# Two transformer layers: linear attention, FP4 FFN, gated linear attention, routed FFN

A Trainium2 kernel in Tile, and a series of changes to it. Each change is traced through the code, then its result is given.

The kernel keeps the activations of 2,048 tokens in four SBUF tiles `x_row`, each holding 4 × 128 rows of `C` features plus a short tail that carries the row's number. The first layer runs linear attention while packed FP4 weights are unpacked between its tiles, then a gated FFN; the second runs chunked gated linear attention in `gla`. `route` ranks each batch's 1,024 scores and scatters the rows ranked below `TOPK` into the DRAM buffer `picked`; `ffn` loads them as `xs`, processes them and scatters them to `out` by the row number in column `C`, after `unpicked` has stored all rows of the batch. Matrix products go through two PSUM pools of four banks each, and phase pools such as `s1`, `s2` and `s34` open and close beside the long-lived ones. The tile framework derives all semaphores and slot reuse from the tiles that each instruction reads and writes.

## The inputs

The reference program's inputs, by name, type and shape:

~~~text
L0_attn_x: float32 [2, 1024, 512]
L0_attn_cos: float32 [1024, 32]
L0_attn_sin: float32 [1024, 32]
L0_attn_Wq: float32 [512, 512]
L0_attn_Wk: float32 [512, 512]
L0_attn_Wv: float32 [512, 512]
L0_attn_Wo: float32 [512, 512]
L0_ffn_gate_up_packed: int32 [2816, 64]
L0_ffn_gate_up_scales: float16 [4, 2816]
L0_ffn_down_packed: int32 [512, 176]
L0_ffn_down_scales: float16 [11, 512]
L1_attn_Wq: float32 [32, 512]
L1_attn_Wk: float32 [32, 512]
L1_attn_Wog: float32 [512, 512]
L1_attn_Wig: float32 [512, 512]
L1_attn_Wo: float32 [512, 512]
L1_attn_g_norm_w: float32 [512]
L1_ffn_router_weight: float32 [512]
L1_ffn_router_bias: float32 [1]
L1_ffn_w1: float32 [512, 2048]
L1_ffn_b1: float32 [2048]
L1_ffn_w2: float32 [2048, 512]
L1_ffn_b2: float32 [512]
~~~

## The kernel

This version passes the check below.

~~~python
from contextlib import ExitStack
import numpy as np
import concourse.bass as bass
import concourse.tile as tile
from concourse import mybir
from concourse._compat import with_exitstack
F32 = mybir.dt.float32
F32R = mybir.dt.float32r
F16 = mybir.dt.float16
BF16 = mybir.dt.bfloat16
I32 = mybir.dt.int32
AF = mybir.ActivationFunctionType
ALU = mybir.AluOpType
AX = mybir.AxisListType
PSUM = bass.MemoryType.PSUM
DRAM = bass.MemoryType.DRAM
P = 128
B, T, C = 2, 1024, 512
NB = 4
KC = C // P
I_FF = 1408
NI = I_FF // P
DFF = 2048
NF = DFF // P
TOPK = 512
ROW = C + 4
CH = 64
FG = 2 * NI
CODE = -(1 << 31) + 0x0E000000
UNIT = 2.0**14
def _constants():
    t = np.arange(P)
    tt, ii = t[:, None], t[None, :]
    same = (tt // CH) == (ii // CH)
    mid = (ii // CH) * CH + CH // 2 - 1
    e1 = np.where(same & (tt > mid) & (tt <= ii), 1.0, 0.0)
    e1 -= np.where(same & (tt > ii) & (tt <= mid), 1.0, 0.0)
    e2 = np.where(ii < CH, (tt > ii) & (tt < CH), (tt >= CH) & (tt <= ii)) * 1.0
    e3 = (tt <= ii) * 1.0
    parts = {
        "ident": np.eye(P),
        "cm": -np.concatenate([e1, -e1, e2, e3], axis=1),
        "suf": -1.0 * (tt > ii),
        "caus": same & (tt <= ii),
        "tril": ii < tt,
        "heads": np.concatenate([(tt // 32) == (ii // 32), (tt // 32) == np.arange(4)[None, :]], axis=1),
        "one": np.ones((P, 1)),
        "place": tt + P * np.arange(4 * NB)[None, :],
        "eps5": np.full((P, 1), 1e-5),
        "eps6": np.full((P, 1), 1e-6),
        "eps5q": np.full((P, 1), 1e-5 / 4),
    }
    at, n = {}, 0
    for name, a in parts.items():
        at[name] = (n, a.shape[1])
        n += a.shape[1]
    table = np.concatenate([np.asarray(a, np.float32) for a in parts.values()], axis=1)
    shift = (28 - 4 * (t % 8)).astype(np.int32)[:, None]
    return table, at, shift
_TABLE, _AT, _SHIFT = _constants()
@with_exitstack
def body(ctx: ExitStack, tc: tile.TileContext, a: dict, out: bass.AP):
    nc = tc.nc
    cpool = ctx.enter_context(tc.tile_pool(name="const", bufs=1))
    xpool = ctx.enter_context(tc.tile_pool(name="x", bufs=1))
    xtp = ctx.enter_context(tc.tile_pool(name="xT", bufs=3))
    wpool = ctx.enter_context(tc.tile_pool(name="w", bufs=1))
    sp = ctx.enter_context(tc.tile_pool(name="small", bufs=3))
    pmm = ctx.enter_context(tc.tile_pool(name="pmm", bufs=4, space=PSUM))
    pacc = ctx.enter_context(tc.tile_pool(name="pacc", bufs=4, space=PSUM))
    dram = ctx.enter_context(tc.tile_pool(name="dram", bufs=1, space=DRAM))
    def mm_bank(name):
        return pmm.tile([P, 512], F32, tag="mm", name=name)
    def acc_bank(name):
        return pacc.tile([P, 512], F32, tag="acc", name=name)
    table = cpool.tile([P, _TABLE.shape[1]], F32, name="table")
    nc.scalar.dma_start(out=table, in_=a["table"])
    def const(name):
        at, n = _AT[name]
        return table[:, at : at + n]
    ident = const("ident")
    wa0 = wpool.tile([P, 4, KC, C], F32, tag="A", name="wa0")
    Wq, Wk, Wv, Wo = (wa0[:, i] for i in range(4))
    x_row = [xpool.tile([P, 4, ROW], F32, tag=f"x{i}", name=f"x{i}") for i in range(NB)]
    x_t = [x[:, :, :C] for x in x_row]
    for blk in range(NB):
        nc.gpsimd.tensor_copy(
            x_row[blk][:, :, C:], const("place")[:, 4 * blk : 4 * blk + 4].unsqueeze(2).to_broadcast([P, 4, ROW - C])
        )
    def load_w(dst, name):
        nc.sync.dma_start(out=dst, in_=a[name].rearrange("(k p) o -> p k o", p=P))
    def load_xT(blk):
        t = xtp.tile([P, KC, 512], F32, tag="xT", name=f"x0T{blk}")
        nc.sync.dma_start(
            out=t, in_=a["xT"][:, blk * 512 : (blk + 1) * 512].rearrange("(k p) t -> p k t", p=P)
        )
        return t
    load_w(Wk, "WkT")
    xT = {0: load_xT(0)}
    load_w(Wv, "WvT")
    xT[1] = load_xT(1)
    load_w(Wq, "WqT")
    load_w(Wo, "WoT")
    for blk in range(NB):
        nc.scalar.dma_start(
            out=x_t[blk], in_=a["x"][blk * 512 : (blk + 1) * 512, :].rearrange("(c p) d -> p c d", p=P)
        )
    shift = cpool.tile([P, 1], I32, name="shift")
    nc.scalar.dma_start(out=shift, in_=a["shift"])
    gw = cpool.tile([P, KC], F32, name="gw")
    nc.scalar.dma_start(out=gw, in_=a["gw"])
    b1 = cpool.tile([P, NF], F32, name="b1")
    nc.scalar.dma_start(out=b1, in_=a["b1"])
    rw = cpool.tile([P, C], F32, name="rw")
    nc.scalar.dma_start(out=rw, in_=a["rw"].to_broadcast([P, C]))
    b2 = cpool.tile([P, C], F32, name="b2")
    nc.scalar.dma_start(out=b2, in_=a["b2"].to_broadcast([P, C]))
    rb = cpool.tile([P, 1], F32, name="rb")
    nc.scalar.dma_start(out=rb, in_=a["rb"].to_broadcast([P, 1]))
    wqk = cpool.tile([P, KC, 64], F32, name="wqk")
    nc.scalar.dma_start(out=wqk[:, :, 0:32], in_=a["W1qT"].rearrange("(k p) o -> p k o", p=P))
    nc.scalar.dma_start(out=wqk[:, :, 32:64], in_=a["W1kT"].rearrange("(k p) o -> p k o", p=P))
    def layernorm(x, mv, eps="eps5"):
        n = x.shape[1]
        rs = sp.tile([P, 4], F32, tag="rs", name="rs")
        nc.scalar.activation(rs[:, :n], mv[:, :, 1], AF.Sqrt, bias=const(eps))
        nc.vector.reciprocal(rs[:, :n], rs[:, :n])
        for i in range(n):
            nc.vector.tensor_scalar(x[:, i], x[:, i], mv[:, i, 0:1], rs[:, i : i + 1], ALU.subtract, ALU.mult)
    def row_stats(mv, x):
        st = sp.tile([P, 6], F32, tag="st", name="st")
        nc.vector.bn_stats(st, x)
        nc.vector.bn_aggr(mv, st)
    def transposed(x, name):
        pt = mm_bank(name)
        for k in range(KC):
            nc.tensor.transpose(pt[:, k * P : (k + 1) * P], x[:, k * P : (k + 1) * P], ident)
        return pt
    def transpose_block(blk, name):
        t = xtp.tile([P, KC, 512], F32, tag="xT", name=name)
        for i in range(4):
            pt = transposed(x_t[blk][:, i], f"{name}p")
            nc.scalar.copy(t[:, :, i * P : (i + 1) * P], pt.rearrange("p (k t) -> p k t", k=KC))
        return t
    def split_block(blk, name, pool):
        hi = xtp.tile([P, KC, 512], F32R, tag="xT", name=f"{name}h")
        lo = pool.tile([P, KC, 512], F32R, tag="lo", name=f"{name}l")
        for i in range(4):
            pt = transposed(x_t[blk][:, i], f"{name}p").rearrange("p (k t) -> p k t", k=KC)
            cut = slice(i * P, (i + 1) * P)
            nc.scalar.copy(hi[:, :, cut], pt)
            nc.vector.tensor_sub(lo[:, :, cut], pt, hi[:, :, cut].bitcast(F32))
        return hi, lo
    def project(ps, lhs, w, start=True, stop=True):
        for k in range(KC):
            nc.tensor.matmul(ps, lhs[:, k], w[:, k], start=start and k == 0, stop=stop and k == KC - 1)
    fp4 = ctx.enter_context(ExitStack())
    wfp4 = fp4.enter_context(tc.tile_pool(name="wfp4", bufs=1))
    wgu = wfp4.tile([P, KC, 2 * I_FF], F32R, name="wgu")
    wdn = wfp4.tile([P, NI, C], F32, name="wdn")
    gus = wfp4.tile([KC * FG, P], F16, name="gus")
    nc.scalar.dma_start(out=gus, in_=a["gus"].rearrange("k (f p) -> (k f) p", p=P))
    s1 = ctx.enter_context(ExitStack())
    wk = s1.enter_context(tc.tile_pool(name="s1", bufs=2))
    dq = s1.enter_context(tc.tile_pool(name="dq", bufs=2))
    def unpack(dst, packed, scales, n):
        pk = dq.tile([P, 704], I32, tag="pk", name="pk")[:, :n]
        src = bass.AP(packed.tensor, packed.offset, [packed.ap[0], (0, 8), packed.ap[1]])
        nc.sync.dma_start(out=pk, in_=src)
        nc.vector.tensor_scalar(pk, pk, shift, 3, ALU.logical_shift_left, ALU.arith_shift_right)
        nc.vector.tensor_scalar(pk, pk, CODE, None, ALU.bitwise_and)
        half = pk.bitcast(F16).rearrange("p (n two) -> p n two", two=2)[:, :, 1]
        if scales is None:
            nc.gpsimd.tensor_scalar(dst, half, UNIT, None, ALU.mult)
        else:
            sc = dq.tile([P, C], F16, tag="sc", name="sc")[:, :n]
            nc.sync.dma_start(out=sc, in_=scales.to_broadcast([P, n]))
            nc.vector.scalar_tensor_tensor(dst, half, UNIT, sc, ALU.mult, ALU.mult)
    def unpacking():
        n = 704
        for j in range(2 * I_FF // n):
            cut = slice(j * n, (j + 1) * n)
            for g in range(KC):
                yield wgu[:, g, cut], a["gu"][16 * g : 16 * (g + 1), cut], None, n
        for g in range(NI):
            yield wdn[:, g], a["dn"][16 * g : 16 * (g + 1), :], a["dns"][g : g + 1, :], C
    to_unpack = unpacking()
    def unpack_some(n):
        for _ in range(n):
            job = next(to_unpack, None)
            if job is not None:
                unpack(*job)
    def elu1(dst, ps):
        e = wk.tile([P, C], F32, tag="e", name="e")
        nc.vector.tensor_scalar_min(e, ps, 0.0)
        nc.scalar.activation(e, e, AF.Exp)
        nc.vector.scalar_tensor_tensor(dst, ps, 0.0, e, ALU.max, ALU.add)
    for b in range(B):
        kv = [acc_bank(f"kv{b}_{c}") for c in range(KC)]
        pending = None
        def add_kv(i, k, v):
            for c in range(KC):
                nc.tensor.matmul(
                    kv[c][:, : P + 1], k[:, c * P : (c + 1) * P], v[:, c], start=i == 0, stop=i == 7
                )
        for i in range(8):
            lhs = xT[2 * b + i // 4][:, :, (i % 4) * P : (i % 4 + 1) * P]
            kp, vp = mm_bank("kp"), mm_bank("vp")
            project(kp, lhs, Wk)
            project(vp, lhs, Wv)
            if pending is not None:
                add_kv(*pending)
            k = wk.tile([P, C], F32, tag="k", name="k")
            elu1(k, kp)
            v = wk.tile([P, KC, P + 1], F32, tag="v", name="v")
            nc.gpsimd.memset(v[:, :, P : P + 1], 1.0)
            nc.scalar.copy(v[:, :, :P], vp.rearrange("p (c e) -> p c e", c=KC))
            pending = (i, k, v)
            unpack_some(1)
        add_kv(*pending)
        kvm = wk.tile([P, KC, P + 4], F32, tag="kvm", name="kvm", bufs=1)
        heads = const("heads")
        for c in range(KC):
            nc.vector.tensor_mul(kvm[:, c, :P], kv[c][:, :P], heads[:, :P])
            nc.vector.tensor_scalar_mul(kvm[:, c, P:], heads[:, P:], kv[c][:, P : P + 1])
        for j in range(2):
            blk = 2 * b + j
            qT = []
            for c in range(KC):
                qp = mm_bank("qp")
                for k in range(KC):
                    nc.tensor.matmul(
                        qp, Wq[:, k, c * P : (c + 1) * P], xT[blk][:, k], start=k == 0, stop=k == KC - 1
                    )
                q = wk.tile([P, 512], F32, tag="q", name="q", bufs=4)
                elu1(q, qp)
                qT.append(q)
            if blk < 2:
                xT[blk + 2] = load_xT(blk + 2)
            mv = sp.tile([P, 4, 2], F32, tag="mv", name="mv")
            for i in range(4):
                oz = wk.tile([P, KC, 4, 32], F32, tag="oz", name="oz")
                for h in range(2):
                    num = mm_bank("num")[:, : 2 * (P + 4)].rearrange("p (c e) -> p c e", c=2)
                    for c in range(2):
                        nc.tensor.matmul(
                            num[:, c], qT[2 * h + c][:, i * P : (i + 1) * P], kvm[:, 2 * h + c], start=True, stop=True
                        )
                    z = sp.tile([P, 2, 4], F32, tag="z", name="z")
                    nc.vector.tensor_scalar_add(z, num[:, :, P:], 1e-6)
                    nc.vector.reciprocal(z, z)
                    nc.vector.tensor_mul(
                        oz[:, 2 * h : 2 * h + 2],
                        num[:, :, :P].rearrange("p c (h e) -> p c h e", h=4),
                        z.unsqueeze(3).to_broadcast([P, 2, 4, 32]),
                    )
                pt = transposed(oz.rearrange("p c h e -> p (c h e)"), "ozT")
                oT = wk.tile([P, KC, P], F32, tag="oT", name="oT")
                nc.scalar.copy(oT.rearrange("p k t -> p (k t)"), pt)
                ao = acc_bank("ao")
                project(ao, oT, Wo)
                x = x_t[blk][:, i]
                nc.vector.tensor_add(x, ao, x)
                row_stats(mv[:, i], x)
                unpack_some(1)
            layernorm(x_t[blk], mv)
    unpack_some(1000)
    s1.close()
    w1 = wpool.tile([P, KC, DFF], F32, tag="A", name="w1")
    nc.sync.dma_start(out=w1, in_=a["w1"].rearrange("(k p) f -> p k f", p=P))
    with tc.tile_pool(name="s2", bufs=2) as wk2:
        sg = wk2.tile([KC * FG, P], F32, name="sg", bufs=1)
        nc.vector.tensor_copy(sg, gus)
        pg = mm_bank("pg")
        nc.tensor.transpose(pg[:, : KC * FG], sg, ident[: KC * FG, : KC * FG])
        scale = wk2.tile([P, KC * FG], F32, name="scale", bufs=1)
        nc.scalar.copy(scale, pg[:, : KC * FG])
        def scaled_sum(f, parts, name):
            acc = wk2.tile([P, 512], F32, tag=name, name=name)
            for k in range(KC):
                ps = mm_bank(f"{name}p")
                for x in parts:
                    nc.tensor.matmul(
                        ps, wgu[:, k, f * P : (f + 1) * P], x[:, k], start=x is parts[0], stop=x is parts[1]
                    )
                s = scale[:, k * FG + f : k * FG + f + 1]
                if k == 0:
                    nc.scalar.activation(acc, ps, AF.Copy, scale=s)
                else:
                    nc.vector.scalar_tensor_tensor(acc, ps, s, acc, ALU.mult, ALU.add)
            return acc
        for blk in range(NB):
            parts = split_block(blk, "x1T", wk2)
            yp = [acc_bank(f"yp{i}") for i in range(4)]
            pending = None
            def add_y(f, h, part):
                for i in part:
                    nc.tensor.matmul(yp[i], h[:, i * P : (i + 1) * P], wdn[:, f], start=f == 0, stop=f == NI - 1)
            for f in range(NI):
                gate = scaled_sum(f, parts, "gate")
                if pending is not None:
                    add_y(*pending, (0, 1))
                up = scaled_sum(NI + f, parts, "up")
                if pending is not None:
                    add_y(*pending, (2, 3))
                g = wk2.tile([P, 512], F32, tag="g", name="g")
                nc.scalar.activation(g, gate, AF.Silu)
                h = wk2.tile([P, 512], F32, tag="h2", name="h", bufs=3)
                nc.vector.tensor_mul(h, up, g)
                pending = (f, h)
            add_y(*pending, range(4))
            ms = sp.tile([P, 4], F32, tag="ms", name="ms")
            for i in range(4):
                sq = wk2.tile([P, C], F32, tag="sq", name="sq")
                nc.scalar.activation(sq, yp[i], AF.Square, accum_out=ms[:, i : i + 1])
            nc.scalar.activation(ms, ms, AF.Sqrt, bias=const("eps6"), scale=1.0 / C)
            nc.vector.reciprocal(ms, ms)
            mv = sp.tile([P, 4, 2], F32, tag="mv", name="mv")
            for i in range(4):
                x = x_t[blk][:, i]
                nc.vector.scalar_tensor_tensor(x, yp[i], ms[:, i : i + 1], x, ALU.mult, ALU.add)
                row_stats(mv[:, i], x)
            layernorm(x_t[blk], mv)
    fp4.close()
    w34 = ctx.enter_context(tc.tile_pool(name="w34", bufs=1))
    wa1 = w34.tile([P, 3, KC, C], F32, name="wa1")
    for i, name in enumerate(("WogT", "WigT", "W1oT")):
        load_w(wa1[:, i], name)
    Wog, Wig, W1o = (wa1[:, i] for i in range(3))
    w2 = w34.tile([P, NF, C], F32, name="w2")
    nc.sync.dma_start(out=w2, in_=a["w2"].rearrange("(f p) d -> p f d", p=P))
    picked = [dram.tile([TOPK, ROW], F32, name=f"picked{b}") for b in range(B)]
    score = [cpool.tile([P, 8], F32, name=f"score{b}") for b in range(B)]
    index = [cpool.tile([P, 8], I32, name=f"index{b}") for b in range(B)]
    def gla(b, wk):
        xT = [transpose_block(2 * b + g, "x2T") for g in range(2)]
        lp = mm_bank("lp")
        for i in range(8):
            for k in range(KC):
                nc.tensor.matmul(
                    lp[:, i * 64 : (i + 1) * 64],
                    xT[i // 4][:, k, (i % 4) * P : (i % 4 + 1) * P],
                    wqk[:, k],
                    start=k == 0,
                    stop=k == KC - 1,
                )
        lg = lp.rearrange("p (i d) -> p i d", d=64)
        q = wk.tile([P, 8, 32], F32, tag="q3", name="q3", bufs=1)
        k = wk.tile([P, 8, 32], F32, tag="k3", name="k3", bufs=1)
        l = wk.tile([P, 8, 32], F32, tag="l3", name="l3", bufs=1)
        red = sp.tile([P, 8], F32, tag="red", name="red")
        nc.vector.tensor_reduce(red, lg[:, :, :32], AX.X, ALU.max)
        nc.vector.tensor_sub(q, lg[:, :, :32], red.unsqueeze(2).to_broadcast([P, 8, 32]))
        nc.scalar.activation(k, lg[:, :, 32:], AF.Sigmoid)
        nc.scalar.activation(q, q, AF.Exp)
        nc.scalar.activation(l, k, AF.Exp)
        nc.scalar.activation(l, l, AF.Ln, bias=const("one"))
        den = sp.tile([P, 8], F32, tag="den", name="den")
        nc.vector.tensor_reduce(den, q, AX.X, ALU.add)
        nc.vector.reciprocal(den, den)
        nc.vector.tensor_mul(q, q, den.unsqueeze(2).to_broadcast([P, 8, 32]))
        ep = mm_bank("ep")
        nc.tensor.matmul(ep[:, :256], const("suf"), l.rearrange("p i d -> p (i d)"), start=True, stop=True)
        ks = wk.tile([P, 8, 32], F32, tag="ks", name="ks", bufs=1)
        nc.scalar.activation(ks.rearrange("p i d -> p (i d)"), ep[:, :256], AF.Exp)
        nc.vector.tensor_mul(ks, ks, k)
        kd = wk.tile([P, 8, 4, 32], F32, tag="kd", name="kd", bufs=1)
        nc.gpsimd.tensor_copy(kd, ks.unsqueeze(2).to_broadcast([P, 8, 4, 32]))
        l4 = wk.tile([P, 8, 4, 32], F32, tag="l4", name="l4", bufs=1)
        nc.gpsimd.tensor_copy(l4, l.unsqueeze(2).to_broadcast([P, 8, 4, 32]))
        dp = mm_bank("dp")
        for i in range(8):
            nc.tensor.matmul(
                dp[:, i : i + 1], l4[:, i].rearrange("p r d -> p (r d)"), const("one"), start=True, stop=True
            )
        decay = sp.tile([P, 8], F32, tag="decay", name="decay")
        nc.scalar.activation(decay, dp[:, :8], AF.Exp, scale=-1.0)
        S = None
        for g in range(2):
            blk = 2 * b + g
            part = slice(4 * g, 4 * g + 4)
            def flat(x):
                return x[:, part].rearrange("p i d -> p (i d)")
            cp = mm_bank("cp")
            nc.tensor.matmul(cp, flat(l), const("cm"), start=True, stop=True)
            ex = wk.tile([P, 512], F32, tag="ex", name="ex", bufs=1)
            nc.scalar.activation(ex, cp, AF.Exp)
            tp = mm_bank("tp")
            nc.tensor.transpose(tp[:, :P], flat(q), ident)
            nc.tensor.transpose(tp[:, P : 2 * P], flat(k), ident)
            qp, kp = tp[:, :P], tp[:, P : 2 * P]
            qm = wk.tile([P, P], F32, tag="qm", name="qm")
            km = wk.tile([P, P], F32, tag="km", name="km")
            qk = wk.tile([P, P], F32, tag="qk", name="qk")
            qi = wk.tile([P, P], F32, tag="qi", name="qi")
            nc.vector.tensor_mul(qm, qp, ex[:, :P])
            nc.vector.tensor_mul(km, kp, ex[:, P : 2 * P])
            nc.vector.tensor_mul(qk[:, :CH], kp[:, :CH], ex[:, 256 : 256 + CH])
            nc.vector.tensor_mul(qk[:, CH:], qp[:, CH:], ex[:, 256 + CH : 384])
            nc.vector.tensor_mul(qi, qp, ex[:, 384:])
            o = wk.tile([P, 4, C], F32, tag="o", name="o", bufs=1)
            ms = sp.tile([P, 4], F32, tag="ms", name="ms3")
            for i in range(4):
                t = 4 * g + i
                v = x_t[blk][:, i]
                rows = slice(32 * i, 32 * i + 32)
                sc = mm_bank("sc")
                nc.tensor.matmul(sc[:, :P], km[rows], qm[rows], start=True, stop=True)
                nc.tensor.matmul(sc[:CH, P : P + CH], qk[rows, :CH], qk[rows, CH:], start=True, stop=True)
                A = wk.tile([P, P], F32, tag="A3", name="A3")
                nc.vector.tensor_mul(A, sc[:, :P], const("caus"))
                nc.vector.tensor_copy(A[:CH, CH:], sc[:CH, P : P + CH])
                op = acc_bank("op")
                if S is not None:
                    nc.tensor.matmul(op, qi[rows], S[rows], start=True, stop=False)
                nc.tensor.matmul(op, A, v, start=S is None, stop=True)
                if t < 7:
                    up = mm_bank("up3")
                    nc.tensor.matmul(up, kd[:, t].rearrange("p r d -> p (r d)"), v, start=True, stop=True)
                    Sn = wk.tile([P, C], F32, tag="S", name="S")
                    if S is None:
                        nc.vector.tensor_copy(Sn, up)
                    else:
                        nc.vector.scalar_tensor_tensor(Sn, S, decay[:, t : t + 1], up, ALU.mult, ALU.add)
                    S = Sn
                nc.scalar.copy(o[:, i], op)
                sq = wk.tile([P, C], F32, tag="sq3", name="sq3")
                nc.scalar.activation(sq, op, AF.Square, accum_out=ms[:, i : i + 1])
            nc.scalar.activation(ms, ms, AF.Sqrt, bias=const("eps5"), scale=1.0 / C)
            nc.vector.reciprocal(ms, ms)
            mv = sp.tile([P, 4, 2], F32, tag="mv", name="mv")
            for i in range(4):
                pt = transposed(o[:, i], "oT3")
                oT = wk.tile([P, KC, P], F32, tag="oT3", name="oT3")
                nc.scalar.copy(oT.rearrange("p k t -> p (k t)"), pt)
                go = acc_bank("go")
                project(go, xT[g][:, :, i * P : (i + 1) * P], Wig, stop=False)
                project(go, oT, Wog, start=False)
                u = wk.tile([P, C], F32, tag="u", name="u")
                nc.scalar.activation(u, go, AF.Silu)
                nc.vector.scalar_tensor_tensor(u, o[:, i], ms[:, i : i + 1], u, ALU.mult, ALU.mult)
                pt = transposed(u, "uT")
                uT = wk.tile([P, KC, P], F32, tag="uT", name="uT")
                nc.vector.tensor_mul(
                    uT, pt.rearrange("p (k t) -> p k t", k=KC), gw.unsqueeze(2).to_broadcast([P, KC, P])
                )
                ao = acc_bank("ao3")
                project(ao, uT, W1o)
                x = x_t[blk][:, i]
                nc.vector.tensor_add(x, ao, x)
                row_stats(mv[:, i], x)
            layernorm(x_t[blk], mv)
            for i in range(4):
                sq = wk.tile([P, C], F32, tag="sq3", name="sq3")
                nc.vector.scalar_tensor_tensor(
                    sq, x_t[blk][:, i], 1.0, rw, ALU.mult, ALU.mult,
                    accum_out=score[b][:, 4 * g + i : 4 * g + i + 1],
                )
        nc.vector.tensor_scalar_add(score[b], score[b], rb)
    def route(b, wk):
        s = score[b]
        row = wk.tile([P, T], F32, tag="row", name="row", bufs=1)
        for h in range(2):
            rp = mm_bank("rp")
            for i in range(4):
                col = s[:, 4 * h + i : 4 * h + i + 1]
                nc.tensor.transpose(rp[:, i * P : (i + 1) * P], col.to_broadcast([P, P]), ident)
            nc.scalar.copy(row[:, h * 512 : (h + 1) * 512], rp)
        cnt = wk.tile([P, 8, 3], F32, tag="cnt", name="cnt", bufs=1)
        nc.gpsimd.memset(cnt, 0.0)
        for i in range(8):
            col = s[:, i : i + 1]
            cmp = wk.tile([P, T], BF16, tag="sq3", name="cmp")
            if i:
                nc.vector.tensor_scalar(
                    cmp[:, : i * P], row[:, : i * P], col, None, ALU.is_ge, ALU.add, accum_out=cnt[:, i, 0:1]
                )
            nc.vector.tensor_scalar(
                cmp[:, i * P :], row[:, i * P :], col, None, ALU.is_gt, ALU.add, accum_out=cnt[:, i, 1:2]
            )
            nc.vector.scalar_tensor_tensor(
                cmp[:, :P], row[:, i * P : (i + 1) * P], col, const("tril"), ALU.is_equal, ALU.mult,
                accum_out=cnt[:, i, 2:3],
            )
        rank = sp.tile([P, 8], F32, tag="rank", name="rank")
        nc.vector.tensor_reduce(rank, cnt, AX.X, ALU.add)
        nc.vector.tensor_copy(index[b], rank)
        for i in range(8):
            nc.gpsimd.indirect_dma_start(
                out=picked[b][:, :],
                out_offset=bass.IndirectOffsetOnAxis(ap=index[b][:, i : i + 1], axis=0),
                in_=x_row[2 * b + i // 4][:, i % 4],
                in_offset=None,
                bounds_check=TOPK - 1,
                oob_is_err=False,
            )
    def unpicked(b, wk):
        for g in range(2):
            blk = 2 * b + g
            mv = sp.tile([P, 4, 2], F32, tag="mv", name="mv")
            for i in range(4):
                row_stats(mv[:, i], x_t[blk][:, i])
            layernorm(x_t[blk], mv, "eps5q")
            nc.sync.dma_start(
                out=out[blk * 512 : (blk + 1) * 512, :].rearrange("(c p) d -> p c d", p=P), in_=x_t[blk]
            )
    def ffn(b, wk):
        xs = wk.tile([P, 4, ROW], F32, tag="o", name="xs", bufs=1)
        nc.sync.dma_start(out=xs, in_=picked[b].rearrange("(c p) d -> p c d", p=P))
        xsT = xtp.tile([P, KC, 512], F32, tag="xT", name="xsT")
        for i in range(4):
            pt = transposed(xs[:, i], "xsTp")
            nc.scalar.copy(xsT[:, :, i * P : (i + 1) * P], pt.rearrange("p (k t) -> p k t", k=KC))
        yp = [acc_bank(f"zp{i}") for i in range(4)]
        place = sp.tile([P, 4], I32, tag="place", name="place")
        weight = sp.tile([P, 4], F32, tag="weight", name="weight")
        pending = []
        def add_y(i, f, h):
            nc.tensor.matmul(yp[i], h[:, i * P : (i + 1) * P], w2[:, f], start=f == 0, stop=f == NF - 1)
        for f in range(NF):
            hp = mm_bank("hp")
            for k in range(KC):
                nc.tensor.matmul(hp, w1[:, k, f * P : (f + 1) * P], xsT[:, k], start=k == 0, stop=k == KC - 1)
            if len(pending) == 2:
                for i in range(4):
                    add_y(i, *pending[0])
                pending.pop(0)
            h = wk.tile([P, 512], F32, tag=("u", "uT")[f % 2], name="h4")
            nc.scalar.activation(h, hp, AF.Gelu_apprx_tanh, bias=b1[:, f : f + 1])
            pending.append((f, h))
            if f == 4:
                nc.vector.tensor_copy(place, xs[:, :, C])
                for i in range(4):
                    sq = wk.tile([P, C], F32, tag="sq3", name="sq3")
                    nc.vector.scalar_tensor_tensor(
                        sq, xs[:, i, :C], 1.0, rw, ALU.mult, ALU.mult, accum_out=weight[:, i : i + 1]
                    )
                nc.vector.tensor_scalar(weight, weight, rb, 0.5, ALU.add, ALU.mult)
                nc.scalar.activation(weight, weight, AF.Tanh)
                nc.vector.tensor_scalar(weight, weight, 0.25, 0.25, ALU.mult, ALU.add)
                for i in range(4):
                    x = xs[:, i, :C]
                    nc.vector.scalar_tensor_tensor(x, b2, weight[:, i : i + 1], x, ALU.mult, ALU.add)
            if f == 8:
                unpicked(b, wk)
        for i in range(4):
            for f, h in pending:
                add_y(i, f, h)
            x = xs[:, i, :C]
            nc.vector.scalar_tensor_tensor(x, yp[i], weight[:, i : i + 1], x, ALU.mult, ALU.add)
            mv = sp.tile([P, 1, 2], F32, tag="mv4", name="mv4")
            row_stats(mv[:, 0], x)
            layernorm(xs[:, i : i + 1, :C], mv, "eps5q")
            nc.gpsimd.indirect_dma_start(
                out=out[:, :],
                out_offset=bass.IndirectOffsetOnAxis(ap=place[:, i : i + 1], axis=0),
                in_=xs[:, i, :C],
                in_offset=None,
                bounds_check=B * T - 1,
                oob_is_err=False,
            )
    with tc.tile_pool(name="s34", bufs=2) as wk:
        for b in range(B):
            gla(b, wk)
            route(b, wk)
        for b in range(B):
            ffn(b, wk)
def kernel(**inputs):
    import concourse.bacc as bacc
    from concourse.bass_utils import run_bass_kernel_spmd
    def get(name):
        return np.asarray(inputs[name])
    def turned(name):
        return np.ascontiguousarray(get(name).T)
    x = get("L0_attn_x").reshape(B * T, C)
    arrays = {
        "x": np.ascontiguousarray(x),
        "xT": np.ascontiguousarray(x.T),
        "WqT": turned("L0_attn_Wq"),
        "WkT": turned("L0_attn_Wk"),
        "WvT": turned("L0_attn_Wv"),
        "WoT": turned("L0_attn_Wo"),
        "gu": turned("L0_ffn_gate_up_packed"),
        "gus": np.ascontiguousarray(get("L0_ffn_gate_up_scales")),
        "dn": turned("L0_ffn_down_packed"),
        "dns": np.ascontiguousarray(get("L0_ffn_down_scales")),
        "W1qT": turned("L1_attn_Wq"),
        "W1kT": turned("L1_attn_Wk"),
        "WogT": turned("L1_attn_Wog"),
        "WigT": turned("L1_attn_Wig"),
        "W1oT": turned("L1_attn_Wo"),
        "gw": np.ascontiguousarray(get("L1_attn_g_norm_w").reshape(KC, P).T),
        "rw": get("L1_ffn_router_weight").reshape(1, C),
        "rb": get("L1_ffn_router_bias").reshape(1, 1),
        "w1": np.ascontiguousarray(get("L1_ffn_w1")),
        "b1": np.ascontiguousarray(get("L1_ffn_b1").reshape(NF, P).T),
        "w2": np.ascontiguousarray(get("L1_ffn_w2")),
        "b2": get("L1_ffn_b2").reshape(1, C),
        "table": _TABLE,
        "shift": _SHIFT,
    }
    nc = bacc.Bacc("TRN2", target_bir_lowering=False, num_devices=1)
    aps = {
        name: nc.dram_tensor(f"in_{name}", v.shape, mybir.dt.from_np(v.dtype), kind="ExternalInput").ap()
        for name, v in arrays.items()
    }
    out = nc.dram_tensor("out", (B * T, C), F32, kind="ExternalOutput").ap()
    with tile.TileContext(nc) as tc:
        body(tc, aps, out)
    r = run_bass_kernel_spmd(nc, [{f"in_{name}": v for name, v in arrays.items()}], core_ids=[0])
    return r.results[0]["out"].reshape(B, T, C)
~~~

## The check

Each version is built for the chip and then run in the instruction-level simulator with its race detector on. The run must end, and the outputs must be finite and agree with the reference within bounds. A version can fail by a data race (a PSUM bank conflict among them), a semaphore race, a deadlock, NaN or inf, wrong values, a read of memory that it has not written, or a refusal by the build. The simulator fills memory that was never written with NaN and refuses most reads of bytes that still belong to an earlier tile. Tile gives a tile its slot at its first write; tiles of one tag take their slots in the order in which the code first writes them, while other ready work may be reordered; a deadlock over slots is found when the kernel is built.

## Change 1, to the kernel above

~~~diff
--- before.py
+++ after.py
@@ -23,7 +23,7 @@
 DFF = 2048
 NF = DFF // P
 TOPK = 512
-ROW = C + 4
+ROW = C + 8
 CH = 64
 FG = 2 * NI
 CODE = -(1 << 31) + 0x0E000000
@@ -85,7 +85,7 @@
     x_t = [x[:, :, :C] for x in x_row]
     for blk in range(NB):
         nc.gpsimd.tensor_copy(
-            x_row[blk][:, :, C:], const("place")[:, 4 * blk : 4 * blk + 4].unsqueeze(2).to_broadcast([P, 4, ROW - C])
+            x_row[blk][:, :, C : C + 1], const("place")[:, 4 * blk : 4 * blk + 4].unsqueeze(2)
         )
     def load_w(dst, name):
         nc.sync.dma_start(out=dst, in_=a[name].rearrange("(k p) o -> p k o", p=P))
@@ -383,7 +383,7 @@
                 return x[:, part].rearrange("p i d -> p (i d)")
             cp = mm_bank("cp")
             nc.tensor.matmul(cp, flat(l), const("cm"), start=True, stop=True)
-            ex = wk.tile([P, 512], F32, tag="ex", name="ex", bufs=1)
+            ex = wk.tile([P, 512], F32, tag="ex", name="ex")
             nc.scalar.activation(ex, cp, AF.Exp)
             tp = mm_bank("tp")
             nc.tensor.transpose(tp[:, :P], flat(q), ident)
@@ -525,7 +525,7 @@
                 for i in range(4):
                     add_y(i, *pending[0])
                 pending.pop(0)
-            h = wk.tile([P, 512], F32, tag=("u", "uT")[f % 2], name="h4")
+            h = wk.tile([P, 512], F32, tag="u", name="h4", bufs=3)
             nc.scalar.activation(h, hp, AF.Gelu_apprx_tanh, bias=b1[:, f : f + 1])
             pending.append((f, h))
             if f == 4:
~~~

The change sets `ROW` to `C + 8`, fills only column `C` of each `x_row` tile's tail, gives `ex` the pool's two slots, and puts every `h4` under tag `u` with `bufs=3`. Two things are to be checked: whether all pools open alongside `s34` fit in an SBUF partition, and whether every column of `x_row` that the scatter in `route` reads has been written.

Open beside `s34` are `const`, `x`, `xT`, `w`, `small` and `w34`, which take 10,112 + 33,280 + 24,576 + 32,768 + 1,152 + 57,344 = 159,232 bytes of a partition. The Trainium skill's page "SBUF — State Buffer" gives about 208 KiB usable, which leaves about 53,760 bytes. Two `ex` slots and three `u` slots bring `s34` to 56,544, too many; but that total exists only once every tag is declared, those of `ffn` included.

The copy fills column 512 of `x_row`, the scatter reads all 520, and no line writes 513 to 519. That read happens only when a built kernel runs.

Ahead of both stands tag `u`. `gla` is called first, and its `u = wk.tile([P, C], F32, tag="u", name="u")` takes the two slots of `tc.tile_pool(name="s34", bufs=2)`. In `ffn`, at `b` = 0 and `f` = 0, the `h4` line asks the same tag of the same pool for `bufs=3`. Tiles of one tag share one set of slots, which cannot number both two and three, so the build stops at this call.

Verdict: the build refuses it.

Result: the version was refused by the build.

~~~text
AssertionError: In a pool, same tags must have the same bufs, align_bytes and offset, but bufs 3 != 2 or align_bytes 32 != 32 or offset None != None for u
  line 609, in kernel: body(tc, aps, out)
  line 567, in body: ffn(b, wk)
  line 528, in ffn: h = wk.tile([P, 512], F32, tag="u", name="h4", bufs=3)
~~~

## Change 2, to the kernel above

~~~diff
--- before.py
+++ after.py
@@ -23,7 +23,7 @@
 DFF = 2048
 NF = DFF // P
 TOPK = 512
-ROW = C + 4
+ROW = C + 8
 CH = 64
 FG = 2 * NI
 CODE = -(1 << 31) + 0x0E000000
@@ -85,7 +85,7 @@
     x_t = [x[:, :, :C] for x in x_row]
     for blk in range(NB):
         nc.gpsimd.tensor_copy(
-            x_row[blk][:, :, C:], const("place")[:, 4 * blk : 4 * blk + 4].unsqueeze(2).to_broadcast([P, 4, ROW - C])
+            x_row[blk][:, :, C : C + 1], const("place")[:, 4 * blk : 4 * blk + 4].unsqueeze(2)
         )
     def load_w(dst, name):
         nc.sync.dma_start(out=dst, in_=a[name].rearrange("(k p) o -> p k o", p=P))
@@ -383,7 +383,7 @@
                 return x[:, part].rearrange("p i d -> p (i d)")
             cp = mm_bank("cp")
             nc.tensor.matmul(cp, flat(l), const("cm"), start=True, stop=True)
-            ex = wk.tile([P, 512], F32, tag="ex", name="ex", bufs=1)
+            ex = wk.tile([P, 512], F32, tag="ex", name="ex")
             nc.scalar.activation(ex, cp, AF.Exp)
             tp = mm_bank("tp")
             nc.tensor.transpose(tp[:, :P], flat(q), ident)
~~~

The change sets `ROW` to `C + 8`, writes the `place` constant into column `C` alone of each `x_row` tile, and lets `ex` take the pool's two slots. Two things are to be checked: whether every column of `x_row` that the scatter in `route` reads has been written, and whether `s34` with its second `ex` slot fits in SBUF beside the other open pools.

A row of `x_row` now has 520 columns. The load into `x_t[blk]` writes 0 to 511 and the copy from `place` writes 512; no line writes 513 to 519. In `route`, `in_=x_row[2 * b + i // 4][:, i % 4]` reads all 520. That is a fault, but one that only a running kernel meets.

The pool `s34` holds, in bytes per partition: `q3`, `k3`, `l3` and `ks` 4,096; `kd` and `l4` 8,192; `ex` now 2 × 2,048; `qm`, `km`, `qk` and `qi` 4,096; `o`, sized by `xs`, 4 × 520 × 4 = 8,320; `A3` 1,024; `S`, `sq3`, `oT3`, `u` and `uT` 20,480; `row` 4,096; `cnt` 96. The sum is 54,496.

Still open are `const` 10,112, `x` 33,280, `xT` 24,576, `w` 32,768, `small` 1,152 and `w34` 57,344, together 159,232. The Trainium skill's page "SBUF — State Buffer" gives about 208 KiB usable, 212,992 bytes, so at most 53,760 remain. `s34` exceeds that by at least 736 bytes and cannot be placed, so nothing runs.

Verdict: the build refuses it.

Result: the version was refused by the build.

~~~text
ValueError: Not enough space for pool "s34" with 53.21875 kb per partition, max_allocated=0 in MemoryType.SB. There was 52.34375 kb per partition left
  Pool allocated at kernel.py:562
  line 609, in kernel: body(tc, aps, out)
~~~

## Change 3, to the kernel above

~~~diff
--- before.py
+++ after.py
@@ -23,7 +23,7 @@
 DFF = 2048
 NF = DFF // P
 TOPK = 512
-ROW = C + 4
+ROW = C + 8
 CH = 64
 FG = 2 * NI
 CODE = -(1 << 31) + 0x0E000000
~~~

The change sets `ROW` to `C + 8`, which widens the `x_row` tiles, the `picked` buffers and `xs` by four columns each. Two things are to be checked: whether the wider `x_row` and `xs` still fit in SBUF beside the other pools open with `s34`, and whether the broadcast copy of `place` writes every tail column that `route` scatters into `picked`.

Each `x_row` tile is 4 × 520 × 4 = 8,320 bytes, so pool `x` takes 33,280. With `const` 10,112, `xT` 24,576, `w` 32,768, `small` 1,152 and `w34` 57,344 the sum is 159,232 bytes. Tag `o` grows to the 8,320 bytes of `xs`, and `ex` keeps its one slot, so `s34` needs 52,448. Together that is 211,680, under the 212,992 of the roughly 208 KiB that the Trainium skill's page "SBUF — State Buffer" calls usable. The phases with `wfp4` open need less: 208,256 beside `s1` and `dq`, 209,504 beside `s2`.

The copy's destination `x_row[blk][:, :, C:]` and its source width `ROW - C` both follow `ROW`, so columns 512 to 519 of all four chunks are written in all four tiles. The load into `x_t[blk]` writes 0 to 511. The scatter therefore reads 520 written columns, and `picked` has rows of the same 520.

Ties are broken by `is_ge` against the earlier chunks and by `tril` within a chunk, so the ranks are distinct, and those from 0 to 511 fill all 512 rows of `picked`. `xs` then loads only written data, with the row number in column `C`.

Verdict: it passes the check.

Result: the version passed the check.
